# A change to a kernel

A Trainium2 kernel in Tile. Each change is traced through the code before it is run; then its result is given, and at the end why.

## The inputs

From the reference program:

~~~python
kernel_name = 'mk_gps_d1_gnn_r8_e2eb9b'
~~~

The reference program's inputs, by name, type and shape:

~~~text
x: float32 [6250, 256]
src: int32 [106250]
dst: int32 [106250]
edge_attr_64: float32 [106250, 64]
L0_gnn_u: float32 [64, 128]
L0_gnn_W1: float32 [448, 512]
L0_gnn_b1: float32 [512]
L0_gnn_W2: float32 [512, 256]
L0_gnn_b2: float32 [256]
L0_mix_Wq: float32 [4, 256, 256]
L0_mix_Wk: float32 [4, 256, 256]
L0_mix_Wv: float32 [4, 256, 256]
L0_mix_Wo: float32 [4, 256, 256]
L0_mix_bo: float32 [4, 256]
L0_mix_ln1_g: float32 [4, 256]
L0_mix_ln1_b: float32 [4, 256]
L0_mix_W1: float32 [4, 256, 1024]
L0_mix_b1: float32 [4, 1024]
L0_mix_W2: float32 [4, 1024, 256]
L0_mix_b2: float32 [4, 256]
L0_mix_ln2_g: float32 [4, 256]
L0_mix_ln2_b: float32 [4, 256]
L0_ffn_router_w: float32 [32, 256]
L0_ffn_router_b: float32 [32]
L0_ffn_W1: float32 [32, 256, 64]
L0_ffn_b1: float32 [32, 64]
L0_ffn_W2: float32 [32, 64, 256]
L0_ffn_b2: float32 [32, 256]
~~~

## The kernel

This version passes the check below. Parts that the changes do not touch are left out, as marked.

~~~python
from contextlib import ExitStack
import numpy as np
import concourse.bass as bass
import concourse.tile as tile
from concourse import mybir
from concourse._compat import with_exitstack
from concourse.masks import make_identity
F32 = mybir.dt.float32
I32 = mybir.dt.int32
U32 = mybir.dt.uint32
AF = mybir.ActivationFunctionType
ALU = mybir.AluOpType
AX = mybir.AxisListType
PSUM = bass.MemoryType.PSUM
DRAM = bass.MemoryType.DRAM
P = 128
N = 6250
D = 256
E = 106250
DE = 64
NT = (N + P - 1) // P
NG = (N + 511) // 512
HEADS, DH = 8, 32
DEPTH = 4
FF = 1024
NHB = FF // P
GH = 512
NX = 32
XH = 64
EPS = 1e-5
QK_SCALE = DH ** -0.25
ET = (E + P - 1) // P
EB = 4
NEB = (ET + EB - 1) // EB
CB = 2
NTAB = 4
# ... lines 37 to 50 stand in the diff
    const = ctx.enter_context(tc.tile_pool(name="const", bufs=1))
    psum = ctx.enter_context(tc.tile_pool(name="psum", bufs=6, space=PSUM))
    def bank(dtype=F32):
        return psum.tile([P, 512], dtype, name="mm")
    def bank2():
        return psum.tile([P, 2, 512], F32, name="seg", bufs=2)
    ident = const.tile([P, P], F32, name="ident")
    make_identity(nc, ident)
    eps = const.tile([P, 1], F32, name="eps")
# ... lines 60 to 70 stand in the diff
        r = min(P, N - i0 * P)
        return i0, n, r, i0 * P, min(512, N - i0 * P)
    def pairs(n):
        return [(j, min(2, n - j)) for j in range(0, n, 2)]
    def row_bcast(pool, i0, n, name):
        t = pool.tile([P, n], F32, name=name)
        nc.sync.dma_start(out=t, in_=rows[:, i0:i0 + n].to_broadcast([P, n]))
# ... lines 78 to 84 stand in the diff
        rs = small.tile([P, 4], F32, name="rs")
        for j in range(n):
            nc.vector.bn_stats(out=st[:r, j, :], in_=source(j))
# ... lines 88 to 93 stand in the diff
    def transposed(hT, z, n, r, cnt, gcol=None, bcol=None):
        for k in range(2):
            ps = bank()
            for j in range(n):
                nc.tensor.transpose(ps[:, j * P:j * P + r], z[j][:r, k * P:(k + 1) * P], ident[:r, :r])
            if gcol is None:
                nc.scalar.copy(hT[:, k, :cnt], ps[:, :cnt])
            else:
                nc.scalar.activation(hT[:, k, :cnt], ps[:, :cnt], AF.Identity,
                                     bias=col[:, bcol + k:bcol + k + 1], scale=col[:, gcol + k:gcol + k + 1])
    with ExitStack() as body:
        small = body.enter_context(tc.tile_pool(name="small", bufs=3))
        state = body.enter_context(tc.tile_pool(name="state", bufs=1))
        wff = body.enter_context(tc.tile_pool(name="wff", bufs=1))
        ffp = body.enter_context(tc.tile_pool(name="ffp", bufs=1))
        X = state.tile([P, NT, D], F32, name="X")
        qT = state.tile([P, 2, N], F32, name="qT")
        M = state.tile([P, 2, D], F32, name="M")
        FFW, BO, B2 = {}, {}, {}
        def load_w1(l):
            FFW["w1", l] = wff.tile([P, 2, FF], F32, name="w1")
            nc.sync.dma_start(out=FFW["w1", l], in_=w1[l].rearrange("(k p) f -> p k f", p=P))
        def load_w2(l):
            FFW["w2", l] = wff.tile([P, NHB, D], F32, name="w2")
            nc.sync.dma_start(out=FFW["w2", l], in_=w2[l].rearrange("(k p) c -> p k c", p=P))
            B2[l] = row_bcast(wff, (DEPTH + l) * D, D, "b2")
        def load_wo(l):
            FFW["wo", l] = wff.tile([P, 2, D], F32, name="wo")
            nc.sync.dma_start(out=FFW["wo", l], in_=wo[l].rearrange("(k p) c -> p k c", p=P))
        def load_bo(l):
            BO[l] = row_bcast(wff, l * D, D, "bo")
        Z2, HT2 = {}, {}
        def attn_out(l, g):
            i0, n, r, t0, cnt = group(g)
            for j0, m in pairs(n):
                ps = bank().rearrange("p (j d) -> p j d", j=2)
                for j in range(m):
                    c0 = t0 + (j0 + j) * P
                    for k in range(2):
                        nc.tensor.matmul(ps[:r, j, :], qT[:, k, c0:c0 + r], M[:, k, :], start=(k == 0), stop=(k == 1))
                xs = X[:r, i0 + j0:i0 + j0 + m, :]
                nc.vector.tensor_tensor(out=xs, in0=ps[:r, :m, :], in1=xs, op=ALU.add)
                nc.vector.tensor_tensor(out=xs, in0=xs, in1=BO[l][:r].unsqueeze(1).to_broadcast([r, m, D]), op=ALU.add)
            z = [ffp.tile([P, D], F32, name="z2", bufs=4) for _ in range(n)]
            layernorm(small, n, r, lambda j: X[:r, i0 + j, :], lambda j: z[j][:r])
            Z2[g] = z
        def attn_out_t(l, g):
            i0, n, r, t0, cnt = group(g)
            HT2[g] = ffp.tile([P, 2, 512], F32, name="hT2")
            transposed(HT2[g], Z2.pop(g), n, r, cnt, C_G2 + 2 * l, C_B2 + 2 * l)
        HID = {}
        def ff_in(l, g):
            i0, n, r, t0, cnt = group(g)
            h, w = HT2.pop(g), FFW["w1", l]
            HID[g] = []
            for b in range(NHB):
                ps = bank()
                for k in range(2):
                    nc.tensor.matmul(ps[:, :cnt], w[:, k, b * P:(b + 1) * P], h[:, k, :cnt], start=(k == 0), stop=(k == 1))
                hid = ffp.tile([P, 512], F32, name="hid", bufs=NHB)
                c = C_F1 + l * NHB + b
                nc.scalar.activation(hid[:, :cnt], ps[:, :cnt], AF.Gelu, bias=col[:, c:c + 1], scale=1.0)
                HID[g].append(hid)
        def ff_out(l, g):
            i0, n, r, t0, cnt = group(g)
            hid, w = HID.pop(g), FFW["w2", l]
            for j0, m in pairs(n):
                ps = bank().rearrange("p (j d) -> p j d", j=2)
                for j in range(m):
                    c0 = (j0 + j) * P
                    for b in range(NHB):
                        nc.tensor.matmul(ps[:r, j, :], hid[b][:, c0:c0 + r], w[:, b, :], start=(b == 0), stop=(b == NHB - 1))
                xs = X[:r, i0 + j0:i0 + j0 + m, :]
                nc.vector.tensor_tensor(out=xs, in0=ps[:r, :m, :], in1=xs, op=ALU.add)
                nc.vector.tensor_tensor(out=xs, in0=xs, in1=B2[l][:r].unsqueeze(1).to_broadcast([r, m, D]), op=ALU.add)
        with ExitStack() as mix:
            wqp = mix.enter_context(tc.tile_pool(name="wqp", bufs=1))
            ap = mix.enter_context(tc.tile_pool(name="ap", bufs=1))
            ep = mix.enter_context(tc.tile_pool(name="ep", bufs=2))
            for g in range(NG):
                i0, n, r, t0, cnt = group(g)
                nc.sync.dma_start(out=X[:r, i0:i0 + n, :], in_=node_rows(x, i0, n, r))
                if g == 0:
                    WQ = {}
                    def load_wqkv(l):
                        t = wqp.tile([P, 2, 3 * D], F32, name="wqkv")
                        for i, w in enumerate((wq, wv, wk)):
                            nc.sync.dma_start(out=t[:, :, i * D:(i + 1) * D], in_=w[l].rearrange("(k p) c -> p k c", p=P))
                        WQ[l] = t
                    load_wqkv(0)
            srci = ep.tile([P, ET], I32, name="srci", bufs=1)
            srcf = ep.tile([P, ET], F32, name="srcf", bufs=1)
            nc.sync.dma_start(out=srci, in_=src)
            nc.vector.tensor_copy(srcf, srci)
            dumpi = ep.tile([P, 1], I32, name="dumpi", bufs=1)
            dump = ep.tile([P, 1], F32, name="dump", bufs=1)
            nc.gpsimd.iota(dumpi, pattern=[[0, 1]], base=TDUMP, channel_multiplier=1)
            nc.vector.tensor_copy(dump, dumpi)
            earlier = ep.tile([P, P], F32, name="earlier", bufs=1)
            nc.gpsimd.memset(earlier, 1.0)
            nc.gpsimd.affine_select(out=earlier, in_=earlier, compare_op=ALU.is_gt, fill=0.0, base=0,
                                    pattern=[[-1, P]], channel_multiplier=1)
            zero = ep.tile([P, 10 * (DE + 1)], F32, name="zero", bufs=1)
            nc.vector.memset(zero, 0.0)
            for t in tabs:
# ... lines 199 to 205 stand in the diff
                b = steps["load"]
                if b >= NEB:
                    return
                t0 = b * EB
                m = min(CB * EB, ET - t0)
                t = ep.tile([P, CB * EB, DE + 1], F32, name="edge", bufs=3)
                nc.sync.dma_start(out=t[:, :m, :DE], in_=edge[:, t0:t0 + m, :])
                nc.vector.memset(t[:, :m, DE:], 1.0)
                for i in range(CB):
                    EDGE[b + i] = t[:, i * EB:(i + 1) * EB, :]
                steps["load"] = b + CB
            def edge_match():
# ... lines 218 to 225 left out
                for i in range(m):
                    nc.tensor.transpose(ps[:, i, :], srcf[:, t0 + i:t0 + i + 1].to_broadcast([P, P]), ident)
                eq = ep.tile([P, EB, P], F32, name="eq")
                nc.vector.tensor_tensor(out=eq[:, :m], in0=ps[:, :m], in1=idx.unsqueeze(2).to_broadcast([P, m, P]),
                                        op=ALU.is_equal)
                again = ep.tile([P, EB, P], F32, name="again", bufs=1)
                nc.vector.tensor_tensor(out=again[:, :m], in0=eq[:, :m], in1=earlier.unsqueeze(1).to_broadcast([P, m, P]),
                                        op=ALU.mult)
                a = ep.tile([P, EB], F32, name="a")
                nc.vector.tensor_reduce(out=a[:, :m], in_=again[:, :m], axis=AX.X, op=ALU.max)
                nc.vector.scalar_tensor_tensor(out=a[:, :m], in0=idx, scalar=dump, in1=a[:, :m],
                                               op0=ALU.subtract, op1=ALU.mult)
                row = ep.tile([P, EB], I32, name="row", bufs=4)
                nc.vector.tensor_tensor(out=row[:, :m], in0=idx, in1=a[:, :m], op=ALU.subtract)
                EQ[b] = (eq, row, m)
            def edge_add():
                b = steps["add"]
                if b >= steps["match"]:
                    return
                steps["add"] += 1
                eq, row, m = EQ.pop(b)
                e = EDGE.pop(b)
# ... lines 248 to 252 left out
                for i in range(m):
                    nc.gpsimd.indirect_dma_start(
                        out=tabs[i], out_offset=bass.IndirectOffsetOnAxis(ap=row[:, i:i + 1], axis=0),
                        in_=s[:, i, :], in_offset=None, compute_op=ALU.add)
# ... lines 257 to 265 left out
            def norm1(g):
                i0, n, r, t0, cnt = group(g)
                z = [ap.tile([P, D], F32, name="z1", bufs=4) for _ in range(n)]
                layernorm(small, n, r, lambda j: X[:r, i0 + j, :], lambda j: z[j][:r])
                Z1[g] = z
            def norm1_t(l, g):
                i0, n, r, t0, cnt = group(g)
                HT1[g] = ap.tile([P, 2, 512], F32, name="hT1")
                transposed(HT1[g], Z1.pop(g), n, r, cnt, C_G1 + 2 * l, C_B1 + 2 * l)
            def qkv(l, g):
                i0, n, r, t0, cnt = group(g)
                h, w = HT1.pop(g), WQ[l]
                kps = []
                gm = small.tile([P, 2], F32, name="gm")
                for b in range(2):
                    ps = bank()
                    for k in range(2):
                        c = 2 * D + b * P
                        nc.tensor.matmul(ps[:, :cnt], w[:, k, c:c + P], h[:, k, :cnt], start=(k == 0), stop=(k == 1))
                    nc.vector.tensor_reduce(out=gm[:, b:b + 1], in_=ps[:, :cnt], axis=AX.X, op=ALU.max)
                    kps.append(ps)
                alpha = None
                if g:
                    mx = small.tile([P, 2], F32, name="mx")
                    nc.vector.tensor_tensor(out=mx, in0=gm, in1=ctxt["m"], op=ALU.max)
                    alpha = small.tile([P, 2], F32, name="alpha")
                    nc.vector.tensor_tensor(out=alpha, in0=ctxt["m"], in1=mx, op=ALU.subtract)
                    nc.scalar.activation(alpha, alpha, AF.Exp, scale=QK_SCALE)
# ... lines 294 to 296 left out
                nb = small.tile([P, 2], F32, name="nb")
# ... lines 298 to 305 left out
                if g:
                    nc.vector.tensor_tensor(out=ctxt["l"], in0=ctxt["l"], in1=alpha, op=ALU.mult)
                    nc.vector.tensor_tensor(out=ctxt["l"], in0=ctxt["l"], in1=ks, op=ALU.add)
                else:
                    ctxt["l"] = small.tile([P, 2], F32, name="l", bufs=2)
                    nc.vector.tensor_copy(ctxt["l"], ks)
                qs, vs = [], []
                for j in range(n):
                    ps = bank()
                    for k in range(2):
                        nc.tensor.matmul(ps[:r], h[:, k, j * P:j * P + r], w[:, k, :2 * D], start=(k == 0), stop=(k == 1))
                    v = ap.tile([P, D], F32, name="v", bufs=4)
                    nc.scalar.copy(v[:r], ps[:r, D:])
                    q = ap.tile([P, HEADS, DH], F32, name="q", bufs=4)
                    qp = ps[:r, :D].rearrange("p (h d) -> p h d", h=HEADS)
                    qm = small.tile([P, HEADS], F32, name="qm")
                    nc.vector.tensor_reduce(out=qm[:r], in_=qp, axis=AX.X, op=ALU.max)
                    nc.vector.tensor_tensor(out=q[:r], in0=qp, in1=qm[:r].unsqueeze(2).to_broadcast([r, HEADS, DH]),
                                            op=ALU.subtract)
                    nc.scalar.activation(q[:r], q[:r], AF.Exp, scale=QK_SCALE)
                    qs.append(q)
                    vs.append(v)
                for j in range(n):
                    q = qs[j]
                    sm = small.tile([P, HEADS], F32, name="sm")
                    nc.vector.tensor_reduce(out=sm[:r], in_=q[:r], axis=AX.X, op=ALU.add)
                    nc.vector.reciprocal(sm[:r], sm[:r])
                    nc.vector.tensor_tensor(out=q[:r], in0=q[:r], in1=sm[:r].unsqueeze(2).to_broadcast([r, HEADS, DH]),
                                            op=ALU.mult)
                KVQ[g] = (ek, vs, qs, alpha)
            def context(g):
                i0, n, r, t0, cnt = group(g)
                ek, vs, qs, alpha = KVQ.pop(g)
                kt = []
                for b in range(2):
                    ps = bank()
                    for j in range(n):
                        nc.tensor.transpose(ps[:r, j * P:(j + 1) * P], ek[b][:, j * P:j * P + r], ident)
# ... lines 344 to 346 left out
                for k in range(2):
                    ps = bank()
                    for j in range(n):
                        q = qs[j].rearrange("p h d -> p (h d)")
                        nc.tensor.transpose(ps[:, j * P:j * P + r], q[:r, k * P:(k + 1) * P], ident[:r, :r])
                    nc.scalar.copy(qT[:, k, t0:t0 + cnt], ps[:, :cnt])
                ps = bank()[:, :D].rearrange("p (b c) -> p b c", b=2)
# ... lines 354 to 360 left out
                else:
                    for b in range(2):
                        nc.vector.scalar_tensor_tensor(out=ctxt["C"][:, b], in0=ctxt["C"][:, b], scalar=alpha[:, b:b + 1],
                                                       in1=ps[:, b], op0=ALU.mult, op1=ALU.add)
# ... lines 365 to 368 left out
            def context_out(l):
                rl = small.tile([P, 2], F32, name="rl")
                nc.vector.reciprocal(rl, ctxt["l"])
                C = ctxt["C"]
                ps = bank()
                for b in range(2):
                    nc.vector.scalar_tensor_tensor(out=C[:, b], in0=C[:, b], scalar=rl[:, b:b + 1], in1=heads,
                                                   op0=ALU.mult, op1=ALU.mult)
                    nc.tensor.transpose(ps[:, b * P:(b + 1) * P], C[:, b], ident)
                CT = ap.tile([P, 2, P], F32, name="CT")
                nc.vector.tensor_copy(CT, ps[:, :2 * P].rearrange("p (b c) -> p b c", b=2))
                ps = bank().rearrange("p (b c) -> p b c", b=2)
                for b in range(2):
                    nc.tensor.matmul(ps[:, b], CT[:, b], FFW["wo", l][:, b, :], start=True, stop=True)
                nc.vector.tensor_copy(M, ps)
            def start(g):
                i0, n, r, t0, cnt = group(g)
                layernorm(small, n, r, lambda j: X[:r, i0 + j, :], lambda j: X[:r, i0 + j, :])
# ... lines 387 to 389 left out
            load_bo(0)
            load_w1(0)
            load_w2(0)
            for g in range(NG):
                norm1_t(0, g)
                if g + 1 < NG:
                    start(g + 1)
                if g:
                    context(g - 1)
                qkv(0, g)
                edges()
            context(NG - 1)
            for l in range(DEPTH - 1):
                context_out(l)
                load_wqkv(l + 1)
                attn_out(l, 0)
                attn_out_t(l, 0)
                load_wo(l + 1)
                attn_out(l, 1)
                for g in range(NG):
                    ff_in(l, g)
                    edges()
                    if g + 1 < NG:
                        attn_out_t(l, g + 1)
# ... lines 414 to 431 left out
            while steps["add"] < NEB:
# ... lines 433 to 435 left out
        with ExitStack() as gs:
            gw = gs.enter_context(tc.tile_pool(name="gw", bufs=1))
            gp = gs.enter_context(tc.tile_pool(name="gp", bufs=1))
            gwx = gw.tile([P, 2, GH], F32, name="gwx")
            gwe = gw.tile([DE, GH], F32, name="gwe")
            gwu = gw.tile([P, GH], F32, name="gwu")
            gwo = gw.tile([P, GH // P, D], F32, name="gwo")
            nc.sync.dma_start(out=gwx, in_=gw1[0:D, :].rearrange("(k p) h -> p k h", p=P))
            nc.sync.dma_start(out=gwe, in_=gw1[D:D + DE, :])
            nc.sync.dma_start(out=gwu, in_=gw1[D + DE:, :])
            nc.sync.dma_start(out=gwo, in_=gw2.rearrange("(k p) c -> p k c", p=P))
            gb2 = row_bcast(gw, 2 * DEPTH * D, D, "gb2")
            rb = row_bcast(gw, (2 * DEPTH + 1) * D, NX, "rb")
            rw = gw.tile([P, 2, NX], F32, name="rw")
            nc.sync.dma_start(out=rw, in_=rwt.rearrange("(k p) e -> p k e", p=P))
            gb1 = gw.tile([P, GH // P], F32, name="gb1")
            ps = bank()
# ... lines 453 to 470 stand in the diff
                nc.sync.dma_start(out=xt[:r, :n, :], in_=node_rows(x, i0, n, r))
                tb = gp.tile([P, NTAB, 4, DE + 1], F32, name="tb")
                for i in range(NTAB):
                    nc.sync.dma_start(out=tb[:r, i, :n, :], in_=node_rows(tabs[i], i0, n, r))
                XT[g] = (xt, tb)
            def graph_in(g):
                i0, n, r, t0, cnt = group(g)
                xt, tb = XT[g]
                zx = [gp.tile([P, D], F32, name="zx", bufs=4) for _ in range(n)]
                layernorm(small, n, r, lambda j: xt[:r, j, :], lambda j: zx[j][:r])
                nc.vector.tensor_tensor(out=tb[:r, 0:2, :n], in0=tb[:r, 0:2, :n], in1=tb[:r, 2:4, :n], op=ALU.add)
                nc.vector.tensor_tensor(out=tb[:r, 0, :n], in0=tb[:r, 0, :n], in1=tb[:r, 1, :n], op=ALU.add)
                rc = small.tile([P, 4], F32, name="rc")
                nc.vector.tensor_scalar(out=rc[:r, :n], in0=tb[:r, 0, :n, DE], scalar1=1.0, scalar2=None, op0=ALU.max)
                nc.vector.reciprocal(rc[:r, :n], rc[:r, :n])
                ag = gp.tile([P, 4, DE], F32, name="ag")
                nc.vector.tensor_tensor(out=ag[:r, :n], in0=tb[:r, 0, :n, :DE],
                                        in1=rc[:r, :n].unsqueeze(2).to_broadcast([r, n, DE]), op=ALU.mult)
                ZX[g], AGG[g] = zx, ag
            def graph_hidden(g):
                i0, n, r, t0, cnt = group(g)
                xT = gp.tile([P, 2, 512], F32, name="xT")
                transposed(xT, ZX.pop(g), n, r, cnt)
                ag = AGG.pop(g)
                ps = bank()
                for j in range(n):
                    nc.tensor.transpose(ps[:DE, j * P:j * P + r], ag[:r, j, :], ident[:r, :r])
                aT = gp.tile([DE, 512], F32, name="aT")
                nc.vector.tensor_copy(aT[:, :cnt], ps[:DE, :cnt])
                GHID[g] = []
                for b in range(GH // P):
                    ps = bank()
                    for k in range(2):
                        nc.tensor.matmul(ps[:, :cnt], gwx[:, k, b * P:(b + 1) * P], xT[:, k, :cnt], start=(k == 0), stop=False)
                    nc.tensor.matmul(ps[:, :cnt], gwe[:, b * P:(b + 1) * P], aT[:, :cnt], start=False, stop=True)
                    h = gp.tile([P, 512], F32, name="gh", bufs=GH // P)
                    nc.scalar.activation(h[:, :cnt], ps[:, :cnt], AF.Relu, bias=gb1[:, b:b + 1], scale=1.0)
                    GHID[g].append(h)
            def graph_out(g):
# ... lines 510 to 515 stand in the diff
                        c0 = (j0 + j) * P
                        for b in range(GH // P):
                            nc.tensor.matmul(ps[:r, j, :], h[b][:, c0:c0 + r], gwo[:, b, :], start=(b == 0), stop=(b == GH // P - 1))
# ... lines 519 to 557 stand in the diff
            attn_out(l, 1)
            for g in range(NG):
                ff_in(l, g)
                graph_in(g)
                if g + 1 < NG:
                    attn_out_t(l, g + 1)
                if g:
                    graph_out(g - 1)
                if g + 1 < NG:
                    graph_load(g + 1)
                ff_out(l, g)
                if g + 2 < NG:
                    attn_out(l, g + 2)
                graph_hidden(g)
                if g:
# ... lines 573 to 690 stand in the diff
    edge = np.concatenate([edge, np.zeros((P * ET - E, DE), edge.dtype)]).reshape(P, ET, DE)
    def cols(a):
        return np.asarray(a).reshape(-1, P).T
    col = np.concatenate([cols(i[f"L0_mix_{n}"]) for n in ("ln1_g", "ln1_b", "ln2_g", "ln2_b", "b1")]
                         + [cols(i["L0_gnn_b1"]), cols(i["L0_gnn_u"][0])], axis=1)
    row = np.concatenate([np.asarray(i[n]).reshape(-1)
                          for n in ("L0_mix_bo", "L0_mix_b2", "L0_gnn_b2", "L0_ffn_router_b")])[None]
# ... lines 698 to 707 stand in the diff
    from concourse.bass_utils import run_bass_kernel_spmd
    nc = bacc.Bacc("TRN2", target_bir_lowering=False, num_devices=1)
    arrays, args = {}, []
    for name, a in _laid_out(inputs).items():
        a = np.ascontiguousarray(a)
        arrays[f"in_{name}"] = a
        args.append(nc.dram_tensor(f"in_{name}", a.shape, mybir.dt.from_np(a.dtype), kind="ExternalInput").ap())
    args.append(nc.dram_tensor("out_x", (N, D), F32, kind="ExternalOutput").ap())
    with tile.TileContext(nc) as tc:
        graph_layer_kernel(tc, *args)
    r = run_bass_kernel_spmd(nc, [arrays], core_ids=[0])
    return r.results[0]["out_x"]
~~~

## The check

Each version is built for the chip and then run in the instruction-level simulator with its race detector on. The run must end, and the outputs must be finite and agree with the reference within bounds. A version can fail by a data race, a semaphore race, a deadlock, NaN or inf, wrong values, a read of memory that it has not written, or a refusal by the build. The simulator fills memory that was never written with NaN and refuses most reads of bytes that still belong to an earlier tile. Tile gives a tile its slot at its first write; tiles of one tag take their slots in the order in which the code first writes them, while other ready work may be reordered; a deadlock over slots is found when the kernel is built. The race detector takes semaphore waits and drains, with what follows from them, as order. Queue order serves between TensorE's matmuls and transposes, except in the row-tile case below; on another engine it does not order a compute instruction's write after an earlier compute instruction's read, whatever the distance. It also counts as data races, when nothing orders them, two engines on one PSUM bank and 32-partition quadrant, reads included; two matmuls from different row tiles of one tiling mode into one bank and quadrant; and two Pool instructions in which different Q7 cores both read or both write the same 16 partitions, the cores being counted from each operand's start partition. A wait on an engine's compute instruction covers its earlier compute instructions. Most reads of SBUF or PSUM bytes last written under another tensor's name are refused, padding included.

## Change 1, to the kernel above

~~~diff
--- before.py
+++ after.py
@@ -37,14 +37,16 @@
 TROWS = 6400
 TDUMP = NT * P
 SLOTS = N // P + NX
-XROWS = NT * P
+XCAP = NT * P
+XROW = D + 3
+XW = 2 * XH + D + 1
 C_G1, C_B1, C_G2, C_B2 = 0, 8, 16, 24
 C_F1 = 32
 C_GB = 64
 C_U = 68
 NCOL = 69
 @with_exitstack
-def graph_layer_kernel(ctx, tc, x, src, edge, cols, rows, rwt, gw1, gw2, wq, wk, wv, wo, w1, w2, xw1, xw2, out):
+def graph_layer_kernel(ctx, tc, x, src, edge, cols, rows, rwt, gw1, gw2, wq, wk, wv, wo, w1, w2, xw, out):
     nc = tc.nc
     ctx.enter_context(tc.manual_schedule())
     dram = ctx.enter_context(tc.tile_pool(name="dram", bufs=1, space=DRAM))
@@ -60,11 +62,14 @@
     nc.vector.memset(eps, EPS)
     col = const.tile([P, NCOL], F32, name="col")
     nc.sync.dma_start(out=col, in_=cols)
-    expert = const.tile([P, NT], F32, name="expert")
-    rank = const.tile([P, NT], F32, name="rank")
-    run = const.tile([P, NX], F32, name="run")
+    lanes = const.tile([P, P], F32, name="lanes")
+    nc.gpsimd.iota(lanes, pattern=[[1, P]], base=0, channel_multiplier=0, allow_small_or_imprecise_dtypes=True)
+    first = const.tile([P, NX], F32, name="first")
+    nc.gpsimd.iota(first, pattern=[[XCAP, NX]], base=0, channel_multiplier=0, allow_small_or_imprecise_dtypes=True)
+    free = const.tile([P, NX], F32, name="free")
+    spare = const.tile([1, 1], F32, name="spare")
     tabs = [dram.tile([TROWS, DE + 1], F32, name=f"tab{i}") for i in range(NTAB)]
-    x1d = dram.tile([XROWS, D], F32, name="x1d")
+    xtab = dram.tile([NX * XCAP, XROW], F32, name="xtab")
     def group(g):
         i0 = 4 * g
         n = min(4, NT - i0)
@@ -78,7 +83,7 @@
         return t
     def node_rows(t, i0, n, r):
         return t[i0 * P:i0 * P + (n - 1) * P + r, :].rearrange("(j p) d -> p j d", p=r)
-    def layernorm(small, n, r, source, dest):
+    def layernorm(small, n, r, source, dest, keep=None):
         st = small.tile([P, 4, 6], F32, name="st")
         mv = small.tile([P, 4, 2], F32, name="mv")
         sd = small.tile([P, 4], F32, name="sd")
@@ -88,6 +93,9 @@
             nc.vector.bn_aggr(out=mv[:r, j, :], in_=st[:r, j, :])
         nc.scalar.activation(sd[:r, :n], mv[:r, :n, 1], AF.Sqrt, bias=eps[:r], scale=1.0)
         nc.vector.reciprocal(rs[:r, :n], sd[:r, :n])
+        if keep is not None:
+            nc.vector.tensor_copy(keep[:r, :n, 0], mv[:r, :n, 0])
+            nc.vector.tensor_copy(keep[:r, :n, 1], rs[:r, :n])
         for j in range(n):
             nc.vector.tensor_scalar(out=dest(j), in0=source(j), scalar1=mv[:r, j, 0:1], scalar2=rs[:r, j:j + 1],
                                     op0=ALU.subtract, op1=ALU.mult)
@@ -199,7 +207,6 @@
                 tv = t.rearrange("(q p r) c -> q p (r c)", q=TROWS // (P * 10), p=P)
                 for q in range(TROWS // (P * 10)):
                     nc.sync.dma_start(out=tv[q], in_=zero)
-            nc.sync.dma_start(out=x1d[N:XROWS, :], in_=zero[:XROWS - N, :D])
             EDGE, EQ = {}, {}
             steps = {"load": 0, "match": 0, "add": 0}
             def edge_load():
@@ -453,18 +460,18 @@
             for b in range(GH // P):
                 nc.tensor.matmul(ps[:, b:b + 1], gwu[:, b * P:(b + 1) * P], col[:, C_U:C_U + 1], start=True, stop=True)
             nc.vector.tensor_tensor(out=gb1, in0=ps[:, :GH // P], in1=col[:, C_GB:C_GB + GH // P], op=ALU.add)
-            experts = gw.tile([P, NX], F32, name="experts")
-            nc.gpsimd.iota(experts, pattern=[[1, NX]], base=0, channel_multiplier=0, allow_small_or_imprecise_dtypes=True)
             before = gw.tile([P, P], F32, name="before")
             nc.gpsimd.memset(before, 1.0)
             nc.gpsimd.affine_select(out=before, in_=before, compare_op=ALU.is_gt, fill=0.0, base=0,
                                     pattern=[[1, P]], channel_multiplier=-1)
             ones = gw.tile([P, P], F32, name="ones")
             nc.vector.memset(ones, 1.0)
-            nc.vector.memset(run, 0.0)
-            nc.vector.memset(rank, 0.0)
-            nc.vector.memset(expert, -1.0)
-            XT, ZX, AGG, GHID, Z3 = {}, {}, {}, {}, {}
+            nc.vector.tensor_copy(free, first)
+            down = gw.tile([P, NX], F32, name="down")
+            nc.vector.tensor_scalar(out=down, in0=lanes[:, :NX], scalar1=-1.0, scalar2=float(NX), op0=ALU.mult, op1=ALU.add)
+            number = gw.tile([P, NT], I32, name="number")
+            nc.gpsimd.iota(number, pattern=[[P, NT]], base=0, channel_multiplier=1)
+            XT, ZX, AGG, GHID, ROWS = {}, {}, {}, {}, {}
             def graph_load(g):
                 i0, n, r, t0, cnt = group(g)
                 xt = gp.tile([P, 4, D], F32, name="xt", bufs=2)
@@ -510,6 +517,7 @@
                 i0, n, r, t0, cnt = group(g)
                 xt, _ = XT.pop(g)
                 h = GHID.pop(g)
+                rows = gp.tile([P, 4, XROW], F32, name="rows", bufs=1)
                 for j0, m in pairs(n):
                     ps = bank().rearrange("p (j d) -> p j d", j=2)
                     for j in range(m):
@@ -519,39 +527,54 @@
                     xs = X[:r, i0 + j0:i0 + j0 + m, :]
                     nc.vector.tensor_tensor(out=xs, in0=ps[:r, :m, :], in1=xs, op=ALU.add)
                     nc.vector.tensor_tensor(out=xs, in0=xs, in1=gb2[:r].unsqueeze(1).to_broadcast([r, m, D]), op=ALU.add)
-                    nc.vector.tensor_tensor(out=xs, in0=xs, in1=xt[:r, j0:j0 + m, :], op=ALU.add)
-                nc.sync.dma_start(out=node_rows(x1d, i0, n, r), in_=X[:r, i0:i0 + n, :])
-                z = [gp.tile([P, D], F32, name="z3", bufs=4) for _ in range(n)]
-                layernorm(small, n, r, lambda j: X[:r, i0 + j, :], lambda j: z[j][:r])
-                Z3[g] = z
+                    nc.vector.tensor_tensor(out=rows[:r, j0:j0 + m, :D], in0=xs, in1=xt[:r, j0:j0 + m, :], op=ALU.add)
+                nc.vector.tensor_copy(rows[:r, :n, D].bitcast(I32), number[:r, i0:i0 + n])
+                z = gp.tile([P, 4, D], F32, name="z3")
+                layernorm(small, n, r, lambda j: rows[:r, j, :D], lambda j: z[:r, j, :], keep=rows[:, :, D + 1:])
+                ROWS[g] = rows, z
             def route(g):
                 i0, n, r, t0, cnt = group(g)
-                z = Z3.pop(g)
+                rows, z = ROWS.pop(g)
                 zT = gp.tile([P, 2, 512], F32, name="zT")
-                transposed(zT, z, n, r, cnt)
+                transposed(zT, [z[:, j, :] for j in range(n)], n, r, cnt)
+                ps = bank()[:, :n * NX].rearrange("p (j e) -> p j e", e=NX)
                 for j in range(n):
-                    i = i0 + j
-                    ps = bank()
                     for k in range(2):
-                        nc.tensor.matmul(ps[:r, :NX], zT[:, k, j * P:j * P + r], rw[:, k, :], start=(k == 0), stop=(k == 1))
-                    lg = gp.tile([P, NX], F32, name="lg", bufs=2)
-                    nc.vector.tensor_tensor(out=lg[:r], in0=ps[:r, :NX], in1=rb[:r], op=ALU.add)
-                    top = small.tile([P, 8], F32, name="top")
-                    at = small.tile([P, 8], U32, name="at")
-                    ef = expert[:r, i:i + 1]
-                    nc.vector.max(out=top[:r], in_=lg[:r])
-                    nc.vector.max_index(out=at[:r], in_max=top[:r], in_values=lg[:r])
-                    nc.vector.tensor_copy(ef, at[:r, 0:1])
-                    oh = gp.tile([P, NX], F32, name="oh", bufs=2)[:r]
-                    nc.vector.tensor_scalar(out=oh, in0=experts[:r], scalar1=ef, scalar2=None, op0=ALU.is_equal)
-                    ps = bank()
-                    nc.tensor.matmul(ps[:r, :NX], before[:r, :r], oh, start=True, stop=True)
-                    nc.tensor.matmul(ps[:, NX:2 * NX], ones[:r, :], oh, start=True, stop=True)
-                    rk = gp.tile([P, NX], F32, name="rk", bufs=2)
-                    nc.vector.tensor_tensor(out=rk[:r], in0=ps[:r, :NX], in1=run[:r], op=ALU.add)
-                    nc.vector.tensor_tensor(out=rk[:r], in0=rk[:r], in1=oh, op=ALU.mult)
-                    nc.vector.tensor_reduce(out=rank[:r, i:i + 1], in_=rk[:r], axis=AX.X, op=ALU.add)
-                    nc.vector.tensor_tensor(out=run, in0=ps[:, NX:2 * NX], in1=run, op=ALU.add)
+                        nc.tensor.matmul(ps[:r, j, :], zT[:, k, j * P:j * P + r], rw[:, k, :], start=(k == 0), stop=(k == 1))
+                def per_node(a):
+                    return a[:r, :n].unsqueeze(2).to_broadcast([r, n, NX])
+                def per_expert(a):
+                    return a[:r].unsqueeze(1).to_broadcast([r, n, NX])
+                lg = gp.tile([P, 4, NX], F32, name="lg")
+                best = small.tile([P, 4], F32, name="best")
+                nc.vector.tensor_tensor(out=lg[:r, :n], in0=ps[:r], in1=per_expert(rb), op=ALU.add)
+                nc.vector.tensor_reduce(out=best[:r, :n], in_=lg[:r, :n], axis=AX.X, op=ALU.max)
+                nc.vector.tensor_tensor(out=lg[:r, :n], in0=lg[:r, :n], in1=per_node(best), op=ALU.is_equal)
+                nc.vector.tensor_tensor(out=lg[:r, :n], in0=lg[:r, :n], in1=per_expert(down), op=ALU.mult)
+                nc.vector.tensor_reduce(out=best[:r, :n], in_=lg[:r, :n], axis=AX.X, op=ALU.max)
+                oh = gp.tile([P, 4, NX], F32, name="oh")
+                nc.vector.tensor_tensor(out=oh[:r, :n], in0=per_expert(down), in1=per_node(best), op=ALU.is_equal)
+                ps = bank()[:, :n * NX].rearrange("p (j e) -> p j e", e=NX)
+                tot = bank()[:, :NX]
+                nc.tensor.matmul(ps[:r], before[:r, :r], oh[:r, :n], start=True, stop=True)
+                for j in range(n - 1):
+                    nc.tensor.matmul(ps[:r, j + 1:], ones[:r, :r], oh[:r, j:j + 1].to_broadcast([r, n - 1 - j, NX]),
+                                     start=False, stop=True, skip_group_check=True)
+                for j in range(n):
+                    nc.tensor.matmul(tot, ones[:r, :], oh[:r, j], start=(j == 0), stop=(j == n - 1))
+                nc.vector.tensor_tensor(out=lg[:r, :n], in0=ps[:r], in1=per_expert(free), op=ALU.add)
+                nc.vector.tensor_tensor(out=free, in0=tot, in1=free, op=ALU.add)
+                nc.vector.tensor_tensor(out=lg[:r, :n], in0=lg[:r, :n], in1=oh[:r, :n], op=ALU.mult)
+                nc.vector.tensor_reduce(out=best[:r, :n], in_=lg[:r, :n], axis=AX.X, op=ALU.add)
+                to = small.tile([P, 4], I32, name="to")
+                nc.vector.tensor_copy(to[:r, :n], best[:r, :n])
+                for j in range(n):
+                    st = nc.gpsimd.indirect_dma_start(
+                        out=xtab, out_offset=bass.IndirectOffsetOnAxis(ap=to[:r, j:j + 1], axis=0),
+                        in_=rows[:r, j, :], in_offset=None)
+                    tc.declare_no_dep(st.ins, group="xtab", reason="rows of other nodes")
+                    tc.add_to_no_dep_group("xtab", st.ins)
+                    nc.gpsimd.memset(spare, 0.0)
             attn_out(l, 0)
             attn_out_t(l, 0)
             graph_load(0)
@@ -573,118 +596,117 @@
                     route(g - 1)
             graph_out(NG - 1)
             route(NG - 1)
-    small = ctx.enter_context(tc.tile_pool(name="small2", bufs=3))
     mp = ctx.enter_context(tc.tile_pool(name="mp", bufs=1))
     ld = ctx.enter_context(tc.tile_pool(name="ld", bufs=8))
-    lanes = mp.tile([P, P], F32, name="lanes")
-    nc.gpsimd.iota(lanes, pattern=[[1, P]], base=0, channel_multiplier=0, allow_small_or_imprecise_dtypes=True)
-    tokv = mp.tile([P, NT], F32, name="tokv")
-    nc.gpsimd.iota(tokv, pattern=[[P, NT]], base=-N, channel_multiplier=1, allow_small_or_imprecise_dtypes=True)
-    cnt_i = mp.tile([P, NX], I32, name="cnt_i")
-    nc.vector.tensor_scalar(out=cnt_i, in0=run, scalar1=float(P - 1), scalar2=None, op0=ALU.add)
-    nc.vector.tensor_scalar(out=cnt_i, in0=cnt_i, scalar1=7, scalar2=None, op0=ALU.arith_shift_right)
-    tiles = mp.tile([P, NX], F32, name="tiles")
-    nc.vector.tensor_copy(tiles, cnt_i)
+    hbuf = [mp.tile([XH + 1, P], F32, name=f"xh{i}") for i in range(3)]
+    for t in hbuf:
+        nc.vector.memset(t[XH:, :], 1.0)
+    mine = mp.tile([P, 1], F32, name="mine")
+    nc.gpsimd.iota(mine, pattern=[[0, 1]], base=0, channel_multiplier=1, allow_small_or_imprecise_dtypes=True)
+    tok = mp.tile([P, SLOTS], I32, name="tok")
+    nc.gpsimd.iota(tok, pattern=[[0, SLOTS]], base=N, channel_multiplier=0)
+    G, ZT, HX = {}, {}, {}
+    def expert_weights(s):
+        w = ld.tile([P, XW], F32, name="w")
+        if s < NX:
+            nc.sync.dma_start(out=w, in_=xw[s])
+        else:
+            e = nc.sync.value_load(of[s - NX:s - NX + 1, 0:1], min_val=0, max_val=NX - 1)
+            nc.sync.dma_start(out=w, in_=xw[bass.ds(e, 1), :, :].rearrange("o p c -> (o p) c"))
+        G[s] = w
+    def expert_load(s):
+        xg = ld.tile([P, XROW], F32, name="xg")
+        if s < NX:
+            nc.sync.dma_start(out=xg, in_=xtab[s * XCAP:s * XCAP + P, :])
+        else:
+            a = nc.sync.value_load(of[s - NX:s - NX + 1, 1:2], min_val=0, max_val=NX * XCAP - P)
+            nc.sync.dma_start(out=xg, in_=xtab[bass.ds(a, P), :])
+        G[s] = (xg, G[s])
+    ahead = 6
+    for s in range(ahead):
+        expert_weights(s)
+    count = mp.tile([P, NX], F32, name="count")
+    nc.vector.tensor_tensor(out=count, in0=free, in1=first, op=ALU.subtract)
+    more_i = mp.tile([P, NX], I32, name="more_i")
+    nc.vector.tensor_scalar(out=more_i, in0=count, scalar1=float(P - 1), scalar2=None, op0=ALU.add)
+    nc.vector.tensor_scalar(out=more_i, in0=more_i, scalar1=7, scalar2=None, op0=ALU.arith_shift_right)
+    more = mp.tile([P, NX], F32, name="more")
+    nc.vector.tensor_scalar(out=more, in0=more_i, scalar1=-1.0, scalar2=0.0, op0=ALU.add, op1=ALU.max)
     ends = mp.tile([P, NX], F32, name="ends")
     one_row = mp.tile([P, NX], F32, name="one_row")
     nc.vector.memset(one_row, 1.0)
-    nc.vector.tensor_tensor_scan(out=ends, data0=one_row, data1=tiles, initial=0.0, op0=ALU.mult, op1=ALU.add)
-    offs = mp.tile([P, NX], F32, name="offs")
-    nc.vector.tensor_tensor(out=offs, in0=ends, in1=tiles, op=ALU.subtract)
-    nc.vector.tensor_scalar(out=offs, in0=offs, scalar1=float(P), scalar2=None, op0=ALU.mult)
-    ge = mp.tile([P, SLOTS, NX], F32, name="ge")
-    nc.vector.tensor_tensor(out=ge, in0=ends.unsqueeze(1).to_broadcast([P, SLOTS, NX]),
-                            in1=lanes[:, :SLOTS].unsqueeze(2).to_broadcast([P, SLOTS, NX]), op=ALU.is_le)
-    et = mp.tile([P, SLOTS], F32, name="et")
-    nc.vector.tensor_reduce(out=et, in_=ge, axis=AX.X, op=ALU.add)
-    ei = mp.tile([P, SLOTS], I32, name="ei")
-    nc.vector.tensor_scalar(out=ei, in0=et, scalar1=float(NX - 1), scalar2=None, op0=ALU.min)
-    onehot = mp.tile([P, NT, NX], F32, name="onehot")
-    nc.vector.tensor_tensor(out=onehot, in0=lanes[:, :NX].unsqueeze(1).to_broadcast([P, NT, NX]),
-                            in1=expert.unsqueeze(2).to_broadcast([P, NT, NX]), op=ALU.is_equal)
-    nc.vector.tensor_tensor(out=onehot, in0=onehot, in1=offs.unsqueeze(1).to_broadcast([P, NT, NX]), op=ALU.mult)
-    pos = mp.tile([P, NT], F32, name="pos")
-    nc.vector.tensor_reduce(out=pos, in_=onehot, axis=AX.X, op=ALU.add)
-    posi = mp.tile([P, NT], I32, name="posi")
-    nc.vector.tensor_tensor(out=posi, in0=pos, in1=rank, op=ALU.add)
-    hi_i = mp.tile([P, NT], I32, name="hi_i")
-    lo_i = mp.tile([P, NT], I32, name="lo_i")
-    nc.vector.tensor_scalar(out=hi_i, in0=posi, scalar1=7, scalar2=None, op0=ALU.arith_shift_right)
-    nc.vector.tensor_scalar(out=lo_i, in0=posi, scalar1=P - 1, scalar2=None, op0=ALU.bitwise_and)
-    hi = mp.tile([P, NT], F32, name="hi")
-    lo = mp.tile([P, NT], F32, name="lo")
-    nc.vector.tensor_copy(hi, hi_i)
-    nc.vector.tensor_copy(lo, lo_i)
-    sps = bank()
-    for i in range(NT):
-        r = min(P, N - i * P)
-        a = small.tile([P, P], F32, name="a")
-        b = small.tile([P, SLOTS], F32, name="b")
-        nc.vector.tensor_scalar(out=a[:r], in0=lanes[:r], scalar1=lo[:r, i:i + 1], scalar2=None, op0=ALU.is_equal)
-        nc.vector.tensor_scalar(out=b[:r], in0=lanes[:r, :SLOTS], scalar1=hi[:r, i:i + 1], scalar2=tokv[:r, i:i + 1],
-                                op0=ALU.is_equal, op1=ALU.mult)
-        nc.tensor.matmul(sps[:, :SLOTS], a[:r], b[:r], start=(i == 0), stop=(i == NT - 1))
-    tok = mp.tile([P, SLOTS], I32, name="tok")
-    nc.vector.tensor_scalar(out=tok, in0=sps[:, :SLOTS], scalar1=float(N), scalar2=None, op0=ALU.add)
-    hbuf = [mp.tile([XH + 1, P], F32, name=f"xh{i}") for i in range(3)]
-    for t in hbuf:
-        nc.vector.memset(t[XH:, :], 1.0)
-    G, ZT, HX = {}, {}, {}
-    def expert_load(s):
-        xg = ld.tile([P, D], F32, name="xg")
-        nc.gpsimd.indirect_dma_start(out=xg, out_offset=None, in_=x1d,
-                                     in_offset=bass.IndirectOffsetOnAxis(ap=tok[:, s:s + 1], axis=0))
-        e = nc.sync.value_load(ei[0:1, s:s + 1], min_val=0, max_val=NX - 1)
-        wa = ld.tile([P, 2, XH], F32, name="wa")
-        nc.sync.dma_start(out=wa, in_=xw1[bass.ds(e, 1), :, :].rearrange("o (p k) h -> p (o k) h", k=2))
-        wb = ld.tile([XH + 1, D + 1], F32, name="wb")
-        nc.sync.dma_start(out=wb, in_=xw2[bass.ds(e, 1), :, :].rearrange("o h c -> (o h) c"))
-        G[s] = (xg, wa, wb)
-    def expert_norm(s):
-        xg = G[s][0]
-        ZT[s] = z = ld.tile([P, D], F32, name="z")
-        layernorm(small, 1, P, lambda j: xg, lambda j: z)
-    def expert_norm_t(s):
-        zv = ZT[s].rearrange("p (c k) -> p c k", k=2)
+    nc.vector.tensor_tensor_scan(out=ends, data0=one_row, data1=more, initial=0.0, op0=ALU.mult, op1=ALU.add)
+    which = mp.tile([P, 1], F32, name="which")
+    sel = mp.tile([P, NX], F32, name="sel")
+    nc.vector.tensor_scalar(out=sel, in0=ends, scalar1=mine, scalar2=None, op0=ALU.is_le)
+    nc.vector.tensor_reduce(out=which, in_=sel, axis=AX.X, op=ALU.add)
+    nc.vector.tensor_scalar(out=which, in0=which, scalar1=float(NX - 1), scalar2=None, op0=ALU.min)
+    nc.vector.tensor_scalar(out=sel, in0=lanes[:, :NX], scalar1=which, scalar2=None, op0=ALU.is_equal)
+    skip = mp.tile([P, NX], F32, name="skip")
+    nc.vector.tensor_tensor(out=skip, in0=ends, in1=more, op=ALU.subtract)
+    at = mp.tile([P, 4], F32, name="at")
+    nc.vector.tensor_tensor(out=skip, in0=skip, in1=sel, op=ALU.mult)
+    nc.vector.tensor_reduce(out=at[:, 0:1], in_=skip, axis=AX.X, op=ALU.add)
+    nc.vector.tensor_tensor(out=at[:, 0:1], in0=mine, in1=at[:, 0:1], op=ALU.subtract)
+    nc.vector.tensor_scalar(out=at[:, 0:1], in0=at[:, 0:1], scalar1=1.0, scalar2=float(P), op0=ALU.add, op1=ALU.mult)
+    of = mp.tile([P, 2], I32, name="of")
+    nc.vector.tensor_copy(of[:, 0:1], which)
+    nc.vector.tensor_scalar(out=at[:, 1:2], in0=which, scalar1=float(XCAP), scalar2=None, op0=ALU.mult)
+    nc.vector.tensor_tensor(out=at[:, 1:2], in0=at[:, 1:2], in1=at[:, 0:1], op=ALU.add)
+    nc.vector.tensor_scalar(out=of[:, 1:2], in0=at[:, 1:2], scalar1=float(NX * XCAP - P), scalar2=None, op0=ALU.min)
+    for s in range(ahead):
+        expert_load(s)
+    nc.vector.tensor_tensor(out=sel, in0=sel, in1=count, op=ALU.mult)
+    nc.vector.tensor_reduce(out=at[:, 2:3], in_=sel, axis=AX.X, op=ALU.add)
+    nc.vector.tensor_tensor(out=at[:, 2:3], in0=at[:, 2:3], in1=at[:, 0:1], op=ALU.subtract)
+    ps = bank()
+    nc.tensor.transpose(ps[:, :SLOTS - NX], at[:SLOTS - NX, 2:3].to_broadcast([SLOTS - NX, P]), ident[:SLOTS - NX, :SLOTS - NX])
+    used = mp.tile([P, SLOTS], I32, name="used")
+    nc.vector.tensor_scalar(out=used[:, :NX], in0=count, scalar1=mine, scalar2=None, op0=ALU.is_gt)
+    nc.vector.tensor_scalar(out=used[:, NX:], in0=ps[:, :SLOTS - NX], scalar1=mine, scalar2=None, op0=ALU.is_gt)
+    def expert_t(s):
+        xg, w = G[s]
+        z = ld.tile([P, D], F32, name="z", bufs=4)
+        nc.vector.tensor_scalar(out=z, in0=xg[:, :D], scalar1=xg[:, D + 1:D + 2], scalar2=xg[:, D + 2:D + 3],
+                                op0=ALU.subtract, op1=ALU.mult)
+        zv = z.rearrange("p (c k) -> p c k", k=2)
         ps = bank()
         for k in range(2):
             nc.tensor.transpose(ps[:, k * P:(k + 1) * P], zv[:, :, k], ident)
-        ZT[s] = zT = ld.tile([P, 2, P], F32, name="zT")
+        ZT[s] = zT = ld.tile([P, 2, P], F32, name="zT", bufs=4)
         nc.scalar.copy(zT, ps[:, :2 * P].rearrange("p (k c) -> p k c", k=2))
+        nc.vector.copy_predicated(out=tok[:, s:s + 1], mask=used[:, s:s + 1], data=xg[:, D:D + 1].bitcast(I32))
     def expert_hidden(s):
-        xg, wa, wb = G[s]
+        xg, w = G[s]
         zT = ZT.pop(s)
         ps = bank()
         for k in range(2):
-            nc.tensor.matmul(ps[:XH, :P], wa[:, k, :], zT[:, k, :], start=(k == 0), stop=(k == 1))
+            nc.tensor.matmul(ps[:XH, :P], w[:, k * XH:(k + 1) * XH], zT[:, k, :], start=(k == 0), stop=(k == 1))
         h = hbuf[s % 3]
-        nc.scalar.activation(h[:XH, :], ps[:XH, :P], AF.Relu, bias=wb[:XH, D:D + 1], scale=1.0)
+        nc.scalar.activation(h[:XH, :], ps[:XH, :P], AF.Relu, bias=w[:XH, XW - 1:], scale=1.0)
         HX[s] = h
     def expert_out(s):
-        xg, wa, wb = G.pop(s)
+        xg, w = G.pop(s)
         h = HX.pop(s)
         ps = bank()
-        nc.tensor.matmul(ps[:, :D], h, wb[:, :D], start=True, stop=True)
-        o = ld.tile([P, D], F32, name="o")
-        nc.vector.scalar_tensor_tensor(out=o, in0=ps[:, :D], scalar=0.0, in1=xg, op0=ALU.max, op1=ALU.add)
+        nc.tensor.matmul(ps[:, :D], h, w[:XH + 1, 2 * XH:2 * XH + D], start=True, stop=True)
+        o = ld.tile([P, D], F32, name="o", bufs=4)
+        nc.vector.scalar_tensor_tensor(out=o, in0=ps[:, :D], scalar=0.0, in1=xg[:, :D], op0=ALU.max, op1=ALU.add)
         st = nc.gpsimd.indirect_dma_start(out=out, out_offset=bass.IndirectOffsetOnAxis(ap=tok[:, s:s + 1], axis=0),
                                           in_=o, in_offset=None, bounds_check=N - 1, oob_is_err=False)
         tc.declare_no_dep(st.ins, group="out", reason="rows of other nodes")
         tc.add_to_no_dep_group("out", st.ins)
-    ahead = 4
-    for s in range(ahead):
-        expert_load(s)
-    for s in range(SLOTS + 3):
+        nc.gpsimd.memset(spare, 0.0)
+    for s in range(SLOTS + 2):
         if s + ahead < SLOTS:
+            expert_weights(s + ahead)
             expert_load(s + ahead)
-        if s >= 3:
-            expert_out(s - 3)
-        if 2 <= s < SLOTS + 2:
-            expert_hidden(s - 2)
+        if s >= 2:
+            expert_out(s - 2)
         if 1 <= s < SLOTS + 1:
-            expert_norm_t(s - 1)
+            expert_hidden(s - 1)
         if s < SLOTS:
-            expert_norm(s)
+            expert_t(s)
 def _laid_out(i):
     src = np.concatenate([i["src"], np.full(P * ET - E, N, i["src"].dtype)]).reshape(P, ET)
     edge = i["edge_attr_64"]
@@ -698,10 +720,12 @@
     b1 = np.asarray(i["L0_ffn_b1"])
     xw2 = np.concatenate([i["L0_ffn_W2"], i["L0_ffn_b2"][:, None, :]], axis=1)
     xw2 = np.concatenate([xw2, np.concatenate([b1, np.zeros((NX, 1), b1.dtype)], axis=1)[:, :, None]], axis=2)
+    xw2 = np.concatenate([xw2, np.zeros((NX, P - XH - 1, D + 1), b1.dtype)], axis=1)
+    xw = np.concatenate([np.asarray(i["L0_ffn_W1"]).reshape(NX, P, 2 * XH), xw2], axis=2)
     return {
         "x": i["x"], "src": src, "edge": edge, "cols": col, "rows": row, "rwt": np.asarray(i["L0_ffn_router_w"]).T,
         "gw1": i["L0_gnn_W1"], "gw2": i["L0_gnn_W2"], "wq": i["L0_mix_Wq"], "wk": i["L0_mix_Wk"], "wv": i["L0_mix_Wv"],
-        "wo": i["L0_mix_Wo"], "w1": i["L0_mix_W1"], "w2": i["L0_mix_W2"], "xw1": i["L0_ffn_W1"], "xw2": xw2,
+        "wo": i["L0_mix_Wo"], "w1": i["L0_mix_W1"], "w2": i["L0_mix_W2"], "xw": xw,
     }
 def kernel(**inputs):
     import concourse.bacc as bacc
~~~

### Trace

1. The diff in order.
 - Constants: `XCAP = 6272`, `XROW = 259`, `XW = 385`. The arguments `xw1` and `xw2` become `xw`.
 - Const pool: `lanes`, `first`, `free` and `spare` replace `expert`, `rank` and `run`. The DRAM tile `x1d` becomes `xtab` of `[NX * XCAP, XROW]`, 200704 rows.
 - `layernorm` gains `keep`, two copies into columns 257 and 258 of a row.
 - The zero store into `x1d[N:XROWS]` is removed.
 - Graph setup: `free` starts as `first`; `down` and `number` are added.
 - `graph_out`: tag `rows` (one buffer) receives X plus xt, the node number, mean and reciprocal deviation; `z3` becomes one tile.
 - `route`: batched logits, two PSUM banks for the counts, and an indirect scatter into `xtab`.
 - Tail: contiguous loads from `xtab`, the `of` table, masked `tok`, `ahead = 6`, a three-stage pipeline.
 - Host: `xw` packed to `[32, 128, 385]`.

2. Host packing. `L0_ffn_W1` reshaped to `(NX, P, 2 * XH)` puts rows 2p and 2p+1 on partition p, which matches `zv = z.rearrange("p (c k) -> p c k", k=2)`. `xw2` is 257 wide and padded from 65 to 128 rows; 128 + 257 = 385 = `XW`. The bias is `w[:XH, XW - 1:]`, column 384, which is b1. `w[:XH + 1, 128:384]` is W2 with its bias row. These agree.

3. `graph_out`. There are 49 node tiles in 13 groups: group 0 has n=4, r=128; group 12 has n=1, r=106. Columns 0..255 come from the sum, 256 from `number`, 257..258 from `keep`, all on `:r, :n`. The scatter reads `rows[:r, j, :]`, so every byte it reads is written. `number[p,i] = 128*i + p`, below 2^24, so the integer copy is exact. The local `rows` shadows the argument only inside these functions. With one buffer, `route(g-1)` follows `graph_out(g-1)` and precedes `graph_out(g)`; there is no slot cycle.

4. `route` counts. Do the `start=False` matmuls accumulate properly? `before` with `start=True` writes all `n*32` columns on quadrants `:r`, setting the bits. For j=0 the ones matmul adds to blocks 1..3; for j=2 it adds to block 3. For n=1 the loop is empty. The Trainium skill's PSUM page says a matmul without `first_mm` adds where the bit is set, so the prefix counts are right. `tot` is another bank tile, so its own start clears nothing here. `free` is read for `lg` before `in0=tot` updates it. Row numbers reach at most 200703, exact in fp32. `down` = 32 - e makes the lowest tied expert win, as one argmax.

5. `spare` memsets follow each scatter on Pool. They write partition 0 only and nothing reads them; one Q7 core serves that partition, so the different-cores case does not arise.

6. `of` table. `more` = max(ceil(count/128) - 1, 0). For partition q, `which` counts `ends <= q`, capped at 31; `at[:,0] = (q - skip + 1) * 128`. With counts 200 and 300, more = 1, 2 and ends = 1, 3: q=0 gives expert 0 at row 128; q=1 gives expert 1 at 128; q=2 gives 256. Past the last extra slot, `which` = 31 and `at` is at least (more+1)*128, at or above the count, so `used` is 0. The total of extras is at most 48 = `SLOTS - NX`. The address is capped at 200704 - 128, and the reads stay in bounds.

7. Tail slots. Tags `w` and `xg` have 8 buffers. At trip s, `expert_weights(s + ahead)` is written before `expert_out(s - 2)`: at s=2, w[8] needs the slot of w[0], whose last reader is `expert_out(0)` later in that trip. Nine tiles are live in code order. Does it lock? `expert_out(0)` needs h0, w0, xg0 and `tok`, all independent of w[8] and of anything behind it on the sync queue. The DMA waits while TensorE and VectorE proceed. No cycle follows if other ready work may go on; what `manual_schedule` does to that is not shown. This remains a minor risk.

8. `xtab` order. The scatters are declared free of one another, as rows of other nodes; each node gets a unique row. The loads on the sync queue are not put in that group in the printed lines, so their dependence on the scatters remains. No race is shown.

9. Who writes the bytes that `expert_load` reads? The sole writer of `xtab` is the scatter in `route`, one row per node: 6250 of 200704 rows. `xtab[s * XCAP:s * XCAP + P, :]` takes 128 rows whatever the expert's count, and later slots take `xtab[bass.ds(a, P), :]`. There are 80 slots, 10240 rows, against 6250 nodes, so even with every node in a different loaded row at least 3990 row loads cannot be rows of distinct nodes. For a count of 200 the second slot has 72 written rows and 56 never written. No printed memset or DMA initialises `xtab`; the zero loop covers `tabs` only, and the old zero store to the padding of `x1d` is gone. These rows are therefore NaN in the simulator.

10. Does the masking contain it? `used` guards `tok` alone: `copy_predicated` keeps N for unused rows, and `bounds_check=N - 1` drops their stores. The data itself is not guarded. `nc.vector.tensor_scalar(out=z, in0=xg[:, :D], ...)` subtracts and multiplies NaN in those rows, so NaN is computed on the way in every run.

11. Does it reach good rows? `nc.tensor.transpose(ps[:, k * P:(k + 1) * P], zv[:, :, k], ident)` takes tokens on the contraction partitions. The Trainium skill's TensorE page gives a transpose as `out = in.T @ identity`. As arithmetic, NaN times 0 is NaN, so one empty row spoils all 128 columns, and then `zT`, `expert_hidden` and the stored rows. If transpose mode merely moves data, the NaN stays in its token's column: the hidden matmul contracts over features and the second over hidden units, and only dropped rows would be NaN. Even so, NaN appears in `z`, `zT`, `h` and `o`.

12. Weighing. NaN from unwritten `xtab` rows is met on every schedule, first in the VectorE normalisation of a partly filled slot; whether it spreads depends on the transpose. It could instead be labelled at the DMA as an unwritten read. The nine-live-tile ring is only possible. The forecast is NaN on the way, with a pass possible only if intermediate NaN is tolerated and the transpose moves bits.

Verdict before the run: it produces NaN or inf (chance of passing: 27 in 100).

### Result

The version produced NaN or inf.

~~~text
NonfiniteError: xtab_84 has 19943 nan elements, 60.15625%
~~~

## Trying a fix

Step 9 found it. The message's 19943 NaN elements of `xtab_84`, 60.15625% of one `expert_load` of 128 × 259 = 33152, are 77 whole rows no scatter wrote. Later slots pick rows at run time, so every `xtab` row needs finite bytes before the scatters.

~~~diff
--- before.py
+++ after.py
@@ -208,4 +208,7 @@
                 for q in range(TROWS // (P * 10)):
                     nc.sync.dma_start(out=tv[q], in_=zero)
+            for e in range(NX):
+                nc.sync.dma_start(out=xtab[e * XCAP:(e + 1) * XCAP, :].rearrange("(j p) c -> p j c", p=P),
+                                  in_=zero[:, :XROW].unsqueeze(1).to_broadcast([P, NT, XROW]))
             EDGE, EQ = {}, {}
             steps = {"load": 0, "match": 0, "add": 0}
~~~

Thirty-two stores of 49 × 128 rows cover all 200704 rows, so partly filled and surplus slots read zeros, give z = 0, and `used` still drops their output rows. `zero` is 650 wide, enough for 259 columns, and no space is added. The risks are the step-0 source of the store, the order of these stores before the grouped scatters, about 208 MB of extra writes, and a later fault hidden so far. A pass is likelier than not. Chance of passing: 73 in 100.

The patched version passed the check.

The pass confirms that finite bytes in the unwritten `xtab` rows remove the failure and that the race detector accepts the zero stores beside the grouped scatters; the patched version was not run on a chip. The patch cures the fault at a cost of about 208 MB of stores. The try's "every `xtab` row needs finite bytes before the scatters" is too strong: only rows in loaded windows need them, before the loads. Clearing just the unwritten ones after routing, before the loads, should also serve, but that was not run.

## Why change 1 failed

The deciding rule, NaN in memory never written, comes from the stated check. Before the change, `expert_load` gathered by `tok`: an empty position gave N, and `x1d[N:XROWS]` was zeroed, so each row it fetched had been written.

On a chip the empty rows would hold whatever HBM held. Their stores are dropped, so harm needs a NaN or inf in those rows of `z` that spreads through the transpose, which the runs did not test.

The trace in hindsight. Step 9 decided it, and its counts hold: 80 × 128 = 10240, less 6250 is 3990.

Step 12 is false where it puts the NaN "first in the VectorE normalisation of a partly filled slot": the message names `xtab_84`, the DRAM tile that the load reads. The same step did allow for the DMA. Step 10's "computed on the way in every run" and step 11's NaN in `z`, `zT`, `h` and `o` go too far in the same way, for nothing shows that those tiles were reached with NaN.

Step 7's nine live `w` and `xg` tiles over 8 buffers did not lock: a slot deadlock is found when the kernel is built, and both the failing and the patched version were built and run. For step 8, the patched version keeps the declared group and the form of the loads, and it passed with the race detector on. Step 11's question, whether NaN crosses columns in the transpose, stays open; the patched version feeds zeros there instead.

To carry over. When a gather through an index that sends empty places to a zeroed row becomes a contiguous load from a sparsely scattered table, count the rows written in each loaded window; masking the final store does not initialise the rows read.
